# A change to a kernel

A Trainium2 kernel in raw Bass. Each change is traced through the code before it is run; then its result is given, and at the end why.

## The inputs

The reference program's inputs, by name, type and shape:

~~~text
x: float32 [32, 64, 256]
ctx_2048: float32 [32, 64, 256]
L0_attn_Wq: float32 [256, 256]
L0_attn_bq: float32 [256]
L0_attn_Wk: float32 [256, 256]
L0_attn_bk: float32 [256]
L0_attn_Wv: float32 [256, 256]
L0_attn_bv: float32 [256]
L0_xattn_W_q: float32 [64, 64]
L0_xattn_W_k: float32 [64, 64]
L0_xattn_W_v: float32 [64, 64]
L0_xattn_W_o: float32 [64, 64]
L0_ffn_gate_kernel: float32 [256, 8]
L0_ffn_w0_kernel: float32 [8, 256, 512]
L0_ffn_w1_kernel: float32 [8, 256, 512]
L0_ffn_wo_kernel: float32 [8, 512, 256]
~~~

## The kernel

This version passes the check below. Parts that the changes do not touch are left out, as marked.

~~~python
import concourse.bass as bass
from concourse import mybir
from contextlib import ExitStack
F32 = mybir.dt.float32
I32 = mybir.dt.int32
U32 = mybir.dt.uint32
F32R = mybir.dt.float32r
BF16 = mybir.dt.bfloat16
ALU = mybir.AluOpType
ACT = mybir.ActivationFunctionType
AX = mybir.AxisListType.X
NT = 16
D = 256
NE = 8
MLP = 512
CAP = 2048 + 128
NS = 39
RW = 260
SPLIT0, SPLIT, LAT = 20.0, 3.0, 0.15
PARTS = (("v", 0.6), ("p", 0.8), ("v", 0.4), ("t", 0.5), ("a", 0.5), ("t", 2.6), ("v", 1.1), ("p", 1.7), ("t", 1.05),
         ("v", 1.3), ("p", 1.2), ("a", 0.5), ("v", 0.6), ("t", 1.85), ("v", 0.6), ("t", 0.25), ("v", 0.3), ("v", 0.6),
         ("p", 0.8), ("v", 0.35), ("t", 1.3), ("a", 1.4), ("a", 1.4), ("t", 0.95), ("v", 1.3), ("a", 0.55), ("v", 0.6),
         ("t", 1.85), ("v", 0.5), ("p", 0.7), ("t", 0.9), ("v", 0.35), ("v", 0.6), ("p", 0.8), ("v", 0.35), ("t", 0.25),
         ("a", 0.3), ("t", 0.15), ("v", 0.1))
NEED = {2: ((2, 3),), 4: ((1, 5),), 6: ((2, 8), (2, 7), (3, 13)), 7: ((1, 8),), 9: ((1, 12),), 12: ((2, 13),),
        14: ((2, 14), (2, 15), (2, 16)), 19: ((4, 29),), 20: ((3, 23),), 21: ((1, 23),), 22: ((3, 27),),
        24: ((2, 24), (1, 26)), 26: ((2, 27),), 28: ((2, 28), (2, 30)), 36: ((1, 37),)}
GROUPS = ((0, 4), (4, 4), (8, 3), (11, 3), (14, 2))
NTOK = 2048
NEG4 = -4.0e9
EPS = 1e-5
C_ID, C_ROLL, C_UNROLL, C_LTRI, C_ONES = 0, 128, 256, 384, 512
C_MASK8, C_CAUSAL, C_REV, C_EBASE, C_LE, C_EIDX, C_PIDX, C_MHALF = 640, 648, 680, 688, 696, 760, 768, 769
CW = 770
W_QK, W_X, W_G, W_B = 0, 1024, 1536, 1552
WW = 1556
class Eng:
    def __init__(self, eng, sem):
        self.e, self.sem, self.n, self.seen = eng, sem, 0, {}
    def wait(self, *tags):
        for t in tags:
            if t is None:
                continue
            if isinstance(t, list):
                self.wait(*t)
                continue
            sem, val = t
            if self.seen.get(sem.name, 0) < val:
                self.e.wait_ge(sem, val)
                self.seen[sem.name] = val
    def done(self, ins):
        self.n += 1
        ins.then_inc(self.sem, 1)
        return (self.sem, self.n)
class Banks:
    def __init__(self, tensor):
        self.t, self.idle, self.last = tensor, list(range(8)), [None] * 8
    def take(self, eng):
        b = self.idle.pop(0)
        eng.wait(self.last[b])
        return b, self.t[:, b, :]
    def free(self, b, *tags):
        self.last[b] = list(tags)
        self.idle.append(b)
def bc(ap, axis, n):
    a = ap.unsqueeze(axis)
    shape = list(a.shape)
    shape[axis] = n
    return a.broadcast_to(shape)
def program(nc, x, ctx, wpack, cpack, ipack, bvrow, w0, w1, wo, out):
    es = ExitStack()
    with es:
        def sb(name, shape, dt=F32):
            return es.enter_context(nc.sbuf_tensor(name, shape, dt))
        def sem(name):
            return es.enter_context(nc.semaphore(name))
        XS = nc.dram_tensor("xs_scratch", (NE * CAP, RW), F32, kind="Internal").ap()
        WS_LO = nc.dram_tensor("lo_scratch", (3, 128, NE * 1024), BF16, kind="Internal").ap()
        PS = es.enter_context(nc.psum_tensor("ps", [128, 8, 512], F32))
        banks = Banks(PS)
        XF = sb("XF", [128, NT * D])
        X = XF[:, :].rearrange("p (i d) -> p i d", i=NT)
        CTX = sb("CTX", [128, 3, D])
        CP = sb("CP", [128, CW])
        IP = sb("IP", [128, 17], I32)
        WP = sb("WP", [128, WW])
        WH = [sb(n, [128, NE * 1024], F32R) for n in ("WH0", "WH1", "WHO")]
        FA = sb("FA", [128, 4096])
        FB = sb("FB", [128, 4096])
        WL = [t[:, :].bitcast(BF16) for t in (FA, FB, XF)]
        STG = sb("STG", [128, 3, 512])
        KBDF = FA[:, 0:2048]
        KBD = KBDF.rearrange("p (c h n) -> p c h n", c=2, h=8)
        QK = FA[:, 2048:3072].rearrange("p (r j n) -> p r j n", r=2, j=4)
        XT = FA[:, 3072:3584].rearrange("p (c n) -> p c n", c=4)
        WPV = FA[:, 3584:4096].rearrange("p (k m) -> p k m", k=2)
        S1 = FB[:, 0:512]
        BV = FB[:, 512:768]
        PT = FB[:, 1024:2048].rearrange("p (r n) -> p r n", r=2)
        VA = FB[:, 2048:2864].rearrange("p (r h d) -> p r h d", r=3, h=16)
        XN = FB[:, 2864:3376].rearrange("p (r d) -> p r d", r=2)
        OS = FB[:, 3376:3888].rearrange("p (r h d) -> p r h d", r=2, h=16)
        ST = sb("ST", [128, 6])
        MV = sb("MV", [128, NT, 3, 2])
        RS = sb("RS", [128, NT, 3, 2])
        M1 = sb("M1", [128, 2, 16])
        RD = sb("RD", [128, 2, 16])
        XN2F = sb("XN2F", [128, 4 * D])
        XN2 = XN2F[:, :].rearrange("p (r d) -> p r d", r=4)
        QT2 = sb("QT2", [128, 2, 128])
        KB2F = sb("KB2F", [128, 1024])
        KB2 = KB2F[:, :].rearrange("p (c h e) -> p c h e", c=4, h=4)
        VA2F = sb("VA2F", [128, 3 * 528])
        VA2 = VA2F[:, :].rearrange("p (r s h d) -> p r s h d", r=3, s=2, h=8)
        S2 = sb("S2", [128, 512])
        M2 = sb("M2", [128, 2, 8])
        PT2 = sb("PT2", [128, 2, 512])
        RD2 = sb("RD2", [128, 2, 8])
        AOF = sb("AOF", [128, 2 * D])
        AO = AOF[:, :].rearrange("p (r d) -> p r d", r=2)
        XA = sb("XA", [128, 8, RW])
        XT3 = sb("XT3", [128, 2, 128])
        L = sb("L", [128, NT, 8])
        G = sb("G", [128, 2, 11, 4, 8])
        G1 = sb("G1", [128, len(GROUPS), 6, 4])
        TE = sb("TE", [128, 48])
        WS = sb("WS", [128, 2, 4])
        ACC = sb("ACC", [128, NT + 1, 8])
        IDX = sb("IDX", [128, 2, NT], U32)
        TB = sb("TB", [128, 24, 8])
        TL = sb("TL", [128, 64])
        TI = sb("TI", [128, 4, 8], I32)
        TAB = sb("TAB", [128, 2], I32)
        PADROW = XA[:, 7, :]
        XG = VA2F[:, 0:6 * RW].rearrange("p (r n) -> p r n", r=6)
        XH = sb("XH", [128, 2, 128], F32R)
        XL = sb("XL", [128, 2, 128], F32R)
        GH = sb("GH", [128, 4, 128], F32R)
        GL = sb("GL", [128, 4, 128], F32R)
        XB = AOF[:, 0:128].bitcast(BF16).rearrange("p (k n) -> p k n", k=2)
        GB = AOF[:, 128:384].bitcast(BF16).rearrange("p (k n) -> p k n", k=4)
        SG = PT2
        GG = XN2F[:, :].rearrange("p (r n) -> p r n", r=2)
        Y = CTX
        def flat(ap):
            return ap.rearrange("p k n -> p (k n)")
        PE = Eng(nc.tensor, sem("s_pe"))
        AC = Eng(nc.scalar, sem("s_act"))
        DV = Eng(nc.vector, sem("s_dve"))
        PO = Eng(nc.gpsimd, sem("s_pool"))
        SP = Eng(nc.sync, sem("s_sp"))
        v, a, p, t_, s = nc.vector, nc.scalar, nc.gpsimd, nc.tensor, nc.sync
        T = {}
        def load(name, dst, src):
            q = sem("d_" + name)
            s.dma_start(dst, src).then_inc(q, 16)
            T[name] = (q, 16)
        def old(name, i):
            return T[name, i] if i is not None and i >= 0 else None
        def cp(c, n):
            return CP[:, c:c + n]
        ident, roll, unroll = cp(C_ID, 128), cp(C_ROLL, 128), cp(C_UNROLL, 128)
        xv = x.rearrange("(g j p) d -> g p j d", p=128, j=4)
        cv = ctx.rearrange("(i p) d -> i p d", p=128)
        load("x0", X[:, 0:4, :], xv[0])
        load("cp", CP[:, :], cpack)
        load("wp", WP[:, :], wpack[:, 0:WW])
        load("wv", FA[:, 3584:4096], wpack[:, WW:WW + 512])
        load("bv", BV[0:1, :], bvrow)
        for i in range(3):
            load(f"ctx{i}", CTX[:, i, :], cv[i])
        load("ip", IP[:, :], ipack)
        for g in range(1, 4):
            load(f"x{g}", X[:, 4 * g:4 * g + 4, :], xv[g])
        T["va1"] = PO.done(p.memset(VA[:, :, :, 16:17], 1.0))
        T["va2"] = PO.done(p.memset(VA2[:, :, :, :, 32:33], 1.0))
        T["kb2"] = PO.done(p.memset(KB2[:, :, :, :], 0.0))
        T["acc", -1] = PO.done(p.memset(ACC[:, 0, :], 0.0))
        T["xa0"] = PO.done(p.memset(XA[:, :, 256:RW], 0.0))
        T["pad0"] = PO.done(p.memset(PADROW[:, 0:256], 0.0))
        PO.wait(T["ip"], T["pad0"], T["xa0"])
        T["pad"] = PO.done(p.tensor_copy(PADROW[:, 259:260].bitcast(I32), IP[:, 16:17]))
        q_pad = sem("q_pad")
        q_out = [sem(f"q_out{i}") for i in range(NT)]
        AC.wait(T["pad"])
        a.dma_start(XS.rearrange("(e r) n -> r e n", e=NE)[0:128], bc(PADROW, 1, NE)).then_inc(q_pad, 16)
        a.dma_start(out[NTOK:NTOK + 128, :], PADROW[:, 0:D]).then_inc(q_pad, 16)
        T["padded"] = (q_pad, 32)
        PE.wait(T["cp"], T["bv"])
        b, bk = banks.take(PE)
        tag = PE.done(t_.matmul(bk[:, 0:D], CP[0:1, C_ONES:C_ONES + 128], BV[0:1, :], start=True, stop=True))
        DV.wait(tag)
        T["bvb"] = DV.done(v.tensor_copy(BV[:, :], bk[:, 0:D]))
        banks.free(b, T["bvb"])
        aggr = [None]
        def ln_stats(i, k, *deps):
            DV.wait(aggr[0], *deps)
            tag = DV.done(v.bn_stats(ST[:, :], X[:, i, :]))
            DV.wait(tag)
            aggr[0] = tag = DV.done(v.bn_aggr(MV[:, i, k, :], ST[:, :]))
            yield
            PO.wait(tag, T["cp"])
            tag = PO.done(p.tensor_scalar(RS[:, i, k, 0:1], MV[:, i, k, 1:2], EPS, None, ALU.add))
            PO.wait(tag)
            T["rs", i, k] = PO.done(p.tensor_tensor(RS[:, i, k, 1:2], RS[:, i, k, 0:1], cp(C_MHALF, 1), ALU.pow))
            yield
        def normed(dst, i, k, *deps):
            DV.wait(T["rs", i, k], *deps)
            return DV.done(v.tensor_scalar(dst, X[:, i, :], MV[:, i, k, 0:1], RS[:, i, k, 1:2],
                                           ALU.subtract, ALU.mult))
        def a0(i):
            yield from ln_stats(i, 0, T[f"x{i // 4}"])
        def a1(i):
            T["xn", i] = normed(XN[:, i % 2, :], i, 0, old("tr", i - 2))
            yield
        def a2(i):
            xn = XN[:, i % 2, :]
            b, bk = banks.take(PE)
            PE.wait(T["xn", i], T["cp"])
            for c, (k, m) in enumerate(((0, ident), (1, ident), (0, roll), (1, roll))):
                ins = t_.transpose(bk[:, c * 128:(c + 1) * 128], xn[:, k * 128:(k + 1) * 128], m)
            T["tr", i] = PE.done(ins)
            yield
            AC.wait(T["tr", i], old("qkv", i - 1))
            T["xt", i] = AC.done(a.copy(flat(XT), bk))
            banks.free(b, T["xt", i])
            yield
        def a3(i):
            xt, r = XT, i % 2
            PE.wait(T["xt", i], T["wp"], T["wv"])
            b, bk = banks.take(PE)
            for j in range(4):
                c = j % 2
                for k in range(2):
                    o = W_QK + k * 512 + (j // 2) * 256 + c * 128
                    ins = t_.matmul(bk[:, j * 128:(j + 1) * 128], WP[:, o:o + 128], xt[:, 2 * c + k, :],
                                    start=(k == 0), stop=(k == 1))
            qk = PE.done(ins)
            b2, bk2 = banks.take(PE)
            for c in range(2):
                for k in range(2):
                    ins = t_.matmul(bk2[:, c * 128:(c + 1) * 128], xt[:, 2 * c + k, :], WPV[:, k, c * 128:(c + 1) * 128],
                                    start=(k == 0), stop=(k == 1))
            T["qkv", i] = PE.done(ins)
            yield
            DV.wait(qk, T["wp"], old("s1", i - 2), old("kbd", i - 2))
            T["qk", i] = DV.done(v.tensor_tensor(QK[:, r, :, :], bk.rearrange("p (j n) -> p j n", j=4),
                                                 bc(WP[:, W_B:W_B + 4], 2, 128), ALU.add))
            banks.free(b, T["qk", i])
            DV.wait(T["qkv", i], T["bvb"], T["va1"], old("pv", i - 3))
            T["va", i] = DV.done(v.tensor_tensor(VA[:, i % 3, :, 0:16],
                                                 bk2[:, 0:D].rearrange("p (h d) -> p h d", h=16),
                                                 BV[:, :].rearrange("p (h d) -> p h d", h=16), ALU.add))
            banks.free(b2, T["va", i])
            yield
            PO.wait(T["qk", i], T["cp"], old("s1", i - 1))
            for c in range(2):
                T["kbd", i] = PO.done(p.tensor_tensor(KBD[:, c, :, :], bc(QK[:, r, 2 + c, :], 1, 8),
                                                      bc(cp(C_MASK8, 8), 2, 128), ALU.mult))
            yield
        def a4(i):
            r = i % 2
            b, bk = banks.take(PE)
            PE.wait(T["qk", i], T["kbd", i])
            for c in range(2):
                for w in range(4):
                    ins = t_.matmul(bk[32 * w:32 * w + 32, c * 256:(c + 1) * 256], QK[:, r, c, 32 * w:32 * w + 32],
                                    KBD[:, c, :, 32 * w:32 * w + 32], start=True, stop=True)
            T["s1", i] = PE.done(ins)
            yield
            s1 = S1.rearrange("p (h k) -> p h k", h=16)
            DV.wait(T["s1", i], old("pt", i - 1))
            tag = DV.done(v.tensor_tensor(s1, bk.rearrange("p (h k) -> p h k", h=16),
                                          bc(cp(C_CAUSAL, 32), 1, 16), ALU.add))
            banks.free(b, tag)
            DV.wait(tag, old("sub", i - 1))
            tag = DV.done(v.tensor_reduce(M1[:, r, :], s1, AX, ALU.max))
            yield
            PO.wait(tag)
            T["sub", i] = PO.done(p.tensor_tensor(s1, s1, bc(M1[:, r, :], 2, 32), ALU.subtract))
            yield
            AC.wait(T["sub", i])
            T["exp", i] = AC.done(a.activation(S1, S1, ACT.Exp, scale=0.25))
            yield
        def a5(i):
            DV.wait(T["exp", i], old("pv", i - 2))
            T["pt", i] = DV.done(v.transpose(PT[:, i % 2, :], S1))
            yield
        def a6(i):
            r = i % 2
            b, bk = banks.take(PE)
            PE.wait(T["pt", i], T["va", i])
            for h in range(16):
                for w in range(4):
# ... lines 295 to 299 left out
            o = bk[:, 0:272].rearrange("p (h d) -> p h d", h=16)
            DV.wait(T["pv", i], old("os", i - 2))
            tag = DV.done(v.reciprocal(RD[:, r, :], o[:, :, 16]))
            DV.wait(tag, old("perm", i - 2), old("x2a", i - 2))
# ... lines 304 to 306 left out
        def a7(i):
# ... lines 308 to 312 left out
            yield
            PO.wait(T["os", i], T["xn", i])
            T["x2a", i] = PO.done(p.tensor_tensor(X[:, i, 0:128], X[:, i, 0:128],
                                                  OS[:, r, 0:8, :].rearrange("p h d -> p (h d)"), ALU.add))
            DV.wait(T["perm", i], T["xn", i])
            tag = DV.done(v.tensor_tensor(X[:, i, 128:256], X[:, i, 128:256], bk[:, 0:128], ALU.add))
            banks.free(b, tag)
            yield
            yield from ln_stats(i, 1, tag, T["x2a", i])
        def a8(i):
            T["xn2", i] = normed(XN2[:, i % 4, :], i, 1, old("df", i - 4))
            yield
        def a9(i):
            r = i % 2
            xn2 = XN2[:, i % 4, :]
            PE.wait(T["xn2", i], T[f"ctx{i}"], T["wp"])
            b, bk = banks.take(PE)
            for c in range(2):
                t_.matmul(bk[:, 256 + c * 128:256 + (c + 1) * 128], CTX[:, i % 3, c * 128:(c + 1) * 128],
                          WP[:, W_X + 128:W_X + 256], start=True, stop=True)
            for c in range(2):
                ins = t_.matmul(bk[:, c * 128:(c + 1) * 128], xn2[:, c * 128:(c + 1) * 128],
                                WP[:, W_X:W_X + 128], start=True, stop=True)
            qk2 = PE.done(ins)
            b2, bk2 = banks.take(PE)
            v2 = PE.done(t_.matmul(bk2[:, 0:256], WP[:, W_X + 256:W_X + 384], CTX[:, i % 3, :],
                                   start=True, stop=True))
            T["qkv2", i] = v2
            yield
            AC.wait(qk2, T["kb2"], old("s2", i - 1))
            T["qt2", i] = AC.done(a.copy(QT2[:, :, :].rearrange("p c n -> p (c n)"), bk[:, 0:256]))
            for h in range(4):
                q = slice(32 * h, 32 * h + 32)
                T["kbd2", i] = AC.done(a.copy(KB2[q, :, h, :],
                                              bk[q, 256:512].rearrange("p (cb e) -> p cb e", cb=4)))
            banks.free(b, T["kbd2", i])
            yield
            AC.wait(v2, T["va2"], old("pv2", i - 3))
            AC.done(a.copy(VA2[:, i % 3, 0, :, 0:32], bk2[:, 0:256].rearrange("p (h d) -> p h d", h=8)))
            for w in range(4):
                o = 32 * (w ^ 1)
                T["vv2", i] = AC.done(a.copy(VA2[32 * w:32 * w + 32, i % 3, 1, :, 0:32],
                                             bk2[o:o + 32, 0:256].rearrange("p (h d) -> p h d", h=8)))
            banks.free(b2, T["vv2", i])
            yield
        def b0(i):
            r = i % 2
            b, bk = banks.take(PE)
            PE.wait(T["qt2", i], T["kbd2", i])
            for c in range(2):
                for bb in range(2):
                    ins = t_.matmul(bk[64 * bb:64 * bb + 64, c * 256:(c + 1) * 256],
                                    QT2[:, c, 64 * bb:64 * bb + 64],
                                    KB2[:, 2 * c + bb, :, :].rearrange("p h e -> p (h e)"), start=True, stop=True)
            T["s2", i] = PE.done(ins)
            yield
            sv = bk.rearrange("p (h e) -> p h e", h=8)
            DV.wait(T["s2", i], old("sub2", i - 2))
            tag = DV.done(v.tensor_reduce(M2[:, r, :], sv, AX, ALU.max))
            DV.wait(tag, old("pt2", i - 1))
            T["sub2", i] = DV.done(v.tensor_tensor(S2[:, :].rearrange("p (h e) -> p h e", h=8), sv,
                                                   bc(M2[:, r, :], 2, 64), ALU.subtract))
            banks.free(b, T["sub2", i])
            yield
            AC.wait(T["sub2", i])
            T["exp2", i] = AC.done(a.activation(S2[:, :], S2[:, :], ACT.Exp, scale=32.0 ** -0.5))
            yield
        def b1(i):
            DV.wait(T["exp2", i], old("pv2", i - 2))
            T["pt2", i] = DV.done(v.transpose(PT2[:, i % 2, :], S2[:, :]))
            yield
        def b2(i):
            r = i % 2
            b, bk = banks.take(PE)
            PE.wait(T["pt2", i], T["vv2", i])
            for h in range(8):
                for e2 in range(2):
                    for w in range(4):
                        q = slice(32 * w, 32 * w + 32)
                        ins = t_.matmul(bk[q, h * 33:(h + 1) * 33],
                                        PT2[q, r, h * 64 + e2 * 32:h * 64 + e2 * 32 + 32],
# ... lines 394 to 403 left out
            yield
            PO.wait(T["ao", i])
            T["df", i] = PO.done(p.tensor_tensor(AO[:, r, :], XN2[:, i % 4, :], AO[:, r, :], ALU.subtract))
            yield
# ... lines 408 to 421 left out
        def b4(i):
            T["xn3", i] = normed(XA[:, i % 8, 0:D], i, 2, old("scat", owner(i - 8)), T["xa0"],
                                     T["padded"] if i == 7 else None)
            yield
        def b5(i):
            b, bk = banks.take(PE)
            PE.wait(T["xn3", i])
            for k in range(2):
                ins = t_.transpose(bk[:, k * 128:(k + 1) * 128], XA[:, i % 8, k * 128:(k + 1) * 128], ident)
            tag = PE.done(ins)
            yield
            AC.wait(tag, old("lg", i - 1))
            T["xt3", i] = AC.done(a.copy(flat(XT3[:, :, :]), bk[:, 0:256]))
            banks.free(b, T["xt3", i])
            yield
        def b6(i):
            b, bk = banks.take(PE)
            PE.wait(T["xt3", i])
            for k in range(2):
                ins = t_.matmul(bk[:, 0:8], XT3[:, k, :], WP[:, W_G + 8 * k:W_G + 8 * k + 8],
                                start=(k == 0), stop=(k == 1))
            T["lg", i] = PE.done(ins)
            yield
            DV.wait(T["lg", i])
            T["l", i] = DV.done(v.tensor_copy(L[:, i, :], bk[:, 0:8]))
            banks.free(b, T["l", i])
            yield
        q_sc = [sem(f"q_sc{g}") for g in range(len(GROUPS))]
        def dv(ins_waits, make):
            DV.wait(*ins_waits)
            return DV.done(make())
        def owner(i):
            return next((g for g, (o, n) in enumerate(GROUPS) if o <= i < o + n), None)
        def chosen(lg, m, eq, c, r, sel, n, dep):
            yield "v", 0.1
            tag = dv([dep], lambda: v.tensor_reduce(m, lg, AX, ALU.max))
            yield "v", 0.1
            tag = dv([tag], lambda: v.tensor_tensor(eq, lg, bc(m, 2, 8), ALU.is_equal))
            yield "v", 0.1
            tag = dv([tag], lambda: v.tensor_tensor(c, eq, bc(cp(C_REV, 8), 1, n), ALU.mult))
            yield "v", 0.1
            tag = dv([tag], lambda: v.tensor_reduce(r, c, AX, ALU.max))
            yield "v", 0.1
            tag = dv([tag], lambda: v.tensor_tensor(sel, c, bc(r, 2, 8), ALU.is_equal))
            return tag
        def route(g):
# ... lines 468 to 476 left out
            r1 = xa[:, :, 258]
            PO.wait(T["ip"], T["xa0"], T["padded"], old("scat", owner(o - 8)))
            tok = PO.done(p.tensor_copy(xa[:, :, 259].bitcast(I32), IP[:, o:o + n]))
            DV.wait(T["xa0"], T["padded"], old("scat", owner(o - 8)))
# ... lines 481 to 515 left out
            yield "v", 0.1
            tag = dv([tag], lambda: v.tensor_reduce(pp, tts, AX, ALU.add))
            yield "v", 0.1
            idx = dv([tag], lambda: v.tensor_copy(IDX[:, :, o:o + n], pp))
            T["scat", g] = (q_sc[g], 32 * n)
            for j in range(n):
                for k in range(2):
                    yield "p", 1.05
                    PO.wait(tok, w2t, idx, T["xn3", o + n - 1])
                    p.indirect_dma_start(XS, bass.IndirectOffsetOnAxis(IDX[:, k, o + j:o + j + 1], 0),
                                         xa[:, j, :], None).then_inc(q_sc[g], 16)
        srcs = (w0.rearrange("e (k p) m -> e p k m", p=128), w1.rearrange("e (k p) m -> e p k m", p=128),
                wo.rearrange("e (j p) d -> e p j d", p=128))
        q_ld = [sem(f"q_ld{k}") for k in range(3)]
        q_lo = [sem(f"q_lo{k}") for k in range(3)]
        NP = 48
        def piece(n):
            w, c = (2, 0, 1)[n // 16], n % 16
            return w, c, slice(512 * c, 512 * c + 512), STG[:, n % 3, :]
        def split(n):
            if 0 <= n - 2 < NP:
                w, c, cols, st = piece(n - 2)
                lo = st.bitcast(BF16)[:, 0:512]
                DV.wait(T["wh", n - 2])
                tag = DV.done(v.tensor_tensor(lo, st, WH[w][:, cols].bitcast(F32), ALU.subtract))
                SP.wait(tag)
                s.dma_start(WS_LO[w, :, cols], lo).then_inc(q_lo[(n - 2) % 3], 16)
                T["lo", n - 2] = (q_lo[(n - 2) % 3], 16 * ((n - 2) // 3 + 1))
            if 0 <= n - 1 < NP:
                w, c, cols, st = piece(n - 1)
                AC.wait(T["ld", n - 1])
                T["wh", n - 1] = AC.done(a.copy(WH[w][:, cols], st))
            if n < NP:
                w, c, cols, st = piece(n)
                src = srcs[w][c // 2]
                h = c % 2
                SP.wait(old("lo", n - 3))
                if w < 2:
                    ins = s.dma_start(st, src[:, h, :])
                else:
                    ins = s.dma_start(st.rearrange("p (j d) -> p j d", j=2), src[:, 2 * h:2 * h + 2, :])
                ins.then_inc(q_ld[n % 3], 16)
                T["ld", n] = (q_ld[n % 3], 16 * (n // 3 + 1))
        stages = [a0, a1, a2, a3, a4, a5, a6, a7, a8, a9, b0, b1, b2, b3, b4, b5, b6]
        def tile(i):
            for stage in stages:
# ... lines 562 to 565 left out
                if stage is a7 and i == NT - 1:
                    SP.wait(*[T[n, i] for n in ("qkv", "s1", "pv", "os", "perm", "x2a")])
                    for w, t in ((0, FA), (1, FB)):
                        SP.wait(*[T["lo", n] for n in range(16 * w + 16, 16 * w + 32)])
                        load(f"wl{w}", t[:, :].bitcast(BF16), WS_LO[w])
                if stage is b4 and i % 4 == 3:
                    SP.wait(*[T["xn3", k] for k in range(i - 3, i + 1)], *[T["out", k] for k in range(i - 3, i + 1)],
                            *[T["lo", n] for n in range(i - 3, i + 1)])
                    cols = slice(512 * (i - 3), 512 * (i + 1))
                    load(f"wl2_{i}", WL[2][:, cols], WS_LO[2, :, cols])
        ways = {i: tile(i) for i in range(NT)}
        at = {i: (0, 9.0 + 3.0 * (i // 4)) for i in ways}
        ended, free = {}, dict.fromkeys("vpta", 0.0)
        n_split, t_split, routes, routed = 0, SPLIT0, {}, 0
        def ready(i):
            k, t = at[i]
            for d, q in NEED.get(k, ()):
                if i >= d:
                    if (i - d, q) not in ended:
                        return None
                    t = max(t, ended[i - d, q])
            if k == 34 and i >= 8 and ("scat", owner(i - 8)) not in T:
                return None
            if PARTS[k][0] == "t" and len(banks.idle) < (2 if k in (5, 20) else 1):
                return None
            return max(t, free[PARTS[k][0]])
        while ways or routes or n_split < NP + 2:
            can = [(t, i, "tile") for i in ways if (t := ready(i)) is not None]
            if n_split < NP + 2:
                can.append((max(t_split, free["v"]), -1, "split"))
            for g, (way, e, dur, t) in routes.items():
                if e != "t" or banks.idle:
                    can.append((max(t, free[e]), -2, ("route", g)))
            t, i, what = min(can, key=lambda c: c[:2])
            if what == "tile":
                k = at[i][0]
                e, dur = PARTS[k]
                next(ways[i])
                free[e] = t + dur
                ended[i, k] = t + dur + LAT
                at[i] = (k + 1, t + dur + LAT)
                if k + 1 == len(PARTS):
                    assert next(ways.pop(i), 0) == 0
                    while routed < len(GROUPS) and all(
                            (j, len(PARTS) - 1) in ended for j in range(sum(GROUPS[routed]))):
                        way = route(routed)
                        routes[routed] = (way, *next(way), t + dur + LAT)
                        routed += 1
            elif what == "split":
                split(n_split)
                n_split += 1
                free["v"] = t + 0.6
                free["a"] = max(free["a"], t) + 0.5
                t_split = t + SPLIT
            else:
                way, e, dur, _ = routes.pop(what[1])
                free[e] = t + dur
                nxt = next(way, None)
                if nxt:
                    routes[what[1]] = (way, *nxt, t + dur + LAT)
        b, bk = banks.take(PE)
        PE.wait(T["acc", NT - 1])
        tag = PE.done(t_.matmul(bk[:, 0:8], cp(C_ONES, 128), ACC[:, NT, :], start=True, stop=True))
        tb = [TB[:, k, :] for k in range(24)]
        n = tb[0]
# ... lines 631 to 633 left out
        c, cumi, cex, ge, oh, t3, t4 = tb[1:8]
        tag = dv([nt], lambda: v.tensor_scalar(nu, n, 127.0, None, ALU.add))
        tag = dv([tag], lambda: v.tensor_scalar(sh, nu, 7, None, ALU.logical_shift_right))
        tag = dv([tag], lambda: v.tensor_copy(c, sh))
        CL = TB[:, 16:24, :]
        tag = dv([tag], lambda: v.tensor_tensor(CL, bc(c, 1, 8), cp(C_LE, 64).rearrange("p (f e) -> p f e", f=8),
                                                ALU.mult))
        tag = dv([tag], lambda: v.tensor_reduce(cumi, CL, AX, ALU.add))
        tag = dv([tag], lambda: v.tensor_tensor(cex, cumi, c, ALU.subtract))
        pidx = cp(C_PIDX, 1)
# ... lines 644 to 659 left out
        b, bk = banks.take(PE)
# ... lines 661 to 667 left out
        SP.wait(T["tab"], T["padded"], *[T["scat", g] for g in range(len(GROUPS))])
        PE.wait(T["tab"], T["wh", NP - 1], *[T[n] for n in ("wl0", "wl1", "wl2_3", "wl2_7", "wl2_11", "wl2_15")])
        def f0(j):
            SP.wait(old("add", j - 6))
            row = s.value_load(TAB[j:j + 1, 1:2], min_val=0, max_val=NE * CAP - 128)
            s.dma_start(XG[:, j % 6, :], XS[bass.ds(row, 128), :]).then_inc(q_xg[j % 6], 16)
            T["xg", j] = (q_xg[j % 6], 16 * (j // 6 + 1))
# ... lines 675 to 721 left out
        def f4(j):
# ... lines 723 to 735 left out
            t3 = DV.done(v.tensor_tensor(ws[:, 2:3], ws[:, 0:1], ws[:, 1:2], ALU.add))
            AC.wait(T["y", j], t3, old("add", j - 3))
            T["yw", j] = tag = AC.done(a.mul(Y[:, j % 3, :], bk[:, 0:D], ws[:, 2:3]))
            banks.free(b, tag)
            PO.wait(tag, T["xg", j], T["padded"], *[T["out", i] for i in range(NT)], old("add", j - 1))
            p.indirect_dma_start(out, bass.IndirectOffsetOnAxis(XG[:, j % 6, 259:260].bitcast(U32), 0),
                                 Y[:, j % 3, :], None, compute_op=ALU.add).then_inc(q_add, 16)
            T["add", j] = (q_add, 16 * (j + 1))
        fst = [f0, None, f1_, f2, f3, f4]
        for it in range(NS + len(fst)):
            for k in reversed(range(len(fst))):
                if fst[k] is not None and 0 <= it - k < NS:
                    fst[k](it - k)
        s.wait_ge(q_add, 16 * NS)
        SP.wait(T["padded"], *[T["out", i] for i in range(NT)])
def constants():
    import numpy as np
    c = np.zeros((128, CW), np.float32)
    r = np.arange(128)
    nat = (r // 64) * 64 + (r % 64 + 16) % 64
    c[:, C_ID:C_ID + 128] = np.eye(128)
    c[nat, C_ROLL + r] = 1.0
    c[r, C_UNROLL + nat] = 1.0
    c[:, C_LTRI:C_LTRI + 128] = r[:, None] < r[None, :]
    c[:, C_ONES:C_ONES + 128] = 1.0
    c[:, C_MASK8:C_MASK8 + 8] = (r // 16)[:, None] == np.arange(8)
    c[:, C_CAUSAL:C_CAUSAL + 32] = np.where(np.arange(32)[None, :] > (r % 32)[:, None], NEG4, 0.0)
    c[:, C_REV:C_REV + 8] = 8 - np.arange(8)
    c[:, C_EBASE:C_EBASE + 8] = CAP * np.arange(8) + 128
    c[:, C_LE:C_LE + 64] = (np.arange(8)[None, :] <= np.arange(8)[:, None]).reshape(1, 64)
    c[:, C_EIDX:C_EIDX + 8] = np.arange(8)
    c[:, C_PIDX] = r
    c[:, C_MHALF] = -0.5
    ip = np.concatenate([np.arange(NTOK).reshape(16, 128).T, NTOK + r[:, None]], axis=1).astype(np.int32)
    return c, np.ascontiguousarray(ip)
def kernel(**inputs):
    import numpy as np
    import concourse.bacc as bacc
    from concourse import mybir as mb
    from concourse.bass_utils import run_bass_kernel_spmd as run
    f = {k: np.asarray(a) for k, a in inputs.items()}
    wp = np.zeros((128, WW + 512), np.float32)
    qk = np.concatenate([f["L0_attn_Wq"].T, f["L0_attn_Wk"].T], axis=1)
    wp[:, W_QK:W_QK + 1024] = qk.reshape(2, 128, 512).transpose(1, 0, 2).reshape(128, 1024)
    wp[:, WW:] = f["L0_attn_Wv"].T.reshape(2, 128, 256).transpose(1, 0, 2).reshape(128, 512)
    for k, w in enumerate((f["L0_xattn_W_" + n].T for n in "qkvo")):
        o = W_X + 128 * k
        wp[0:64, o:o + 64] = w
        wp[64:128, o + 64:o + 128] = w
    wp[:, W_G:W_G + 16] = f["L0_ffn_gate_kernel"].reshape(2, 128, 8).transpose(1, 0, 2).reshape(128, 16)
    for k, n in enumerate(("L0_attn_bq", "L0_attn_bk")):
        wp[:, W_B + 2 * k:W_B + 2 * k + 2] = f[n].reshape(2, 128).T
    cpk, ipk = constants()
    arrays = {
        "x": f["x"].reshape(NTOK, D), "ctx": f["ctx_2048"].reshape(NTOK, D), "wpack": wp, "cpack": cpk, "ipack": ipk,
        "bvrow": f["L0_attn_bv"].reshape(1, D), "w0": f["L0_ffn_w0_kernel"], "w1": f["L0_ffn_w1_kernel"],
        "wo": f["L0_ffn_wo_kernel"],
    }
    arrays = {"in_" + k: np.ascontiguousarray(a) for k, a in arrays.items()}
    nc = bacc.Bacc("TRN2", target_bir_lowering=False, num_devices=1)
    args = [nc.dram_tensor(k, a.shape, mb.dt.from_np(a.dtype), kind="ExternalInput").ap() for k, a in arrays.items()]
    o = nc.dram_tensor("out_0", (NTOK + 128, D), mb.dt.float32, kind="ExternalOutput").ap()
    program(nc, *args, o)
    r = run(nc, [arrays], core_ids=[0])
    return r.results[0]["out_0"][0:NTOK].reshape(32, 64, D)
~~~

## The check

Each version is built for the chip and then run in the instruction-level simulator with its race detector on. The run must end, and the outputs must be finite and agree with the reference within bounds. A version can fail by a data race, a semaphore race, a deadlock, NaN or inf, wrong values, a read of memory that it has not written, or a refusal by the build. The simulator fills memory that was never written with NaN and refuses most reads of bytes that still belong to an earlier tile. The race detector takes semaphore waits and drains, with what follows from them, as order. Queue order serves between TensorE's matmuls and transposes, except in the row-tile case below; on another engine it does not order a compute instruction's write after an earlier compute instruction's read, whatever the distance. It also counts as data races, when nothing orders them, two engines on one PSUM bank and 32-partition quadrant, reads included; two matmuls from different row tiles of one tiling mode into one bank and quadrant; and two Pool instructions in which different Q7 cores both read or both write the same 16 partitions, the cores being counted from each operand's start partition. A wait on an engine's compute instruction covers its earlier compute instructions. Most reads of SBUF or PSUM bytes last written under another tensor's name are refused, padding included.

## Change 1, to the kernel above

~~~diff
--- before.py
+++ after.py
@@ -16,24 +16,26 @@
 CAP = 2048 + 128
 NS = 39
 RW = 260
-SPLIT0, SPLIT, LAT = 20.0, 3.0, 0.15
-PARTS = (("v", 0.6), ("p", 0.8), ("v", 0.4), ("t", 0.5), ("a", 0.5), ("t", 2.6), ("v", 1.1), ("p", 1.7), ("t", 1.05),
-         ("v", 1.3), ("p", 1.2), ("a", 0.5), ("v", 0.6), ("t", 1.85), ("v", 0.6), ("t", 0.25), ("v", 0.3), ("v", 0.6),
-         ("p", 0.8), ("v", 0.35), ("t", 1.3), ("a", 1.4), ("a", 1.4), ("t", 0.95), ("v", 1.3), ("a", 0.55), ("v", 0.6),
-         ("t", 1.85), ("v", 0.5), ("p", 0.7), ("t", 0.9), ("v", 0.35), ("v", 0.6), ("p", 0.8), ("v", 0.35), ("t", 0.25),
+SPLIT0, SPLIT, LAT, POOL = 20.0, 2.5, 0.2, 2
+PARTS = (("v", 0.6), ("p", 0.8), ("v", 0.4), ("t", 0.5), ("a", 0.6), ("t", 2.6), ("a", 1.0), ("v", 0.75), ("t", 1.0),
+         ("v", 1.3), ("p", 1.0), ("a", 0.55), ("v", 0.6), ("t", 1.6), ("v", 0.6), ("t", 0.25), ("v", 0.25), ("v", 0.6),
+         ("p", 0.8), ("v", 0.35), ("t", 1.75), ("a", 0.55), ("a", 1.35), ("t", 0.9), ("v", 1.3), ("a", 0.55), ("v", 0.6),
+         ("t", 2.0), ("v", 0.6), ("p", 0.7), ("t", 0.5), ("v", 0.35), ("v", 0.6), ("p", 0.8), ("v", 0.35), ("t", 0.25),
          ("a", 0.3), ("t", 0.15), ("v", 0.1))
-NEED = {2: ((2, 3),), 4: ((1, 5),), 6: ((2, 8), (2, 7), (3, 13)), 7: ((1, 8),), 9: ((1, 12),), 12: ((2, 13),),
-        14: ((2, 14), (2, 15), (2, 16)), 19: ((4, 29),), 20: ((3, 23),), 21: ((1, 23),), 22: ((3, 27),),
-        24: ((2, 24), (1, 26)), 26: ((2, 27),), 28: ((2, 28), (2, 30)), 36: ((1, 37),)}
+ALSO = {16: ("p", 0.45)}
+SIDE = (6, 22)
+NEED = {2: ((2, 3),), 4: ((2, 5),), 6: ((2, 8),), 7: ((2, 8), (3, 13)), 8: ((0, 6),), 9: ((1, 12),), 12: ((2, 13),),
+        14: ((2, 14), (2, 15), (2, 16)), 19: ((4, 29),), 20: ((3, 23),), 21: ((2, 23),), 22: ((3, 27),),
+        24: ((2, 24), (1, 26)), 26: ((2, 27),), 27: ((0, 22),), 28: ((2, 28), (2, 30)), 36: ((1, 37),)}
 GROUPS = ((0, 4), (4, 4), (8, 3), (11, 3), (14, 2))
 NTOK = 2048
 NEG4 = -4.0e9
 EPS = 1e-5
 C_ID, C_ROLL, C_UNROLL, C_LTRI, C_ONES = 0, 128, 256, 384, 512
-C_MASK8, C_CAUSAL, C_REV, C_EBASE, C_LE, C_EIDX, C_PIDX, C_MHALF = 640, 648, 680, 688, 696, 760, 768, 769
-CW = 770
+C_MASK2, C_CAUSAL, C_REV, C_EBASE, C_LE, C_EIDX, C_PIDX, C_MHALF = 640, 642, 674, 682, 690, 754, 762, 763
+CW = 764
 W_QK, W_X, W_G, W_B = 0, 1024, 1536, 1552
-WW = 1556
+WW = 1558
 class Eng:
     def __init__(self, eng, sem):
         self.e, self.sem, self.n, self.seen = eng, sem, 0, {}
@@ -89,10 +91,9 @@
         FB = sb("FB", [128, 4096])
         WL = [t[:, :].bitcast(BF16) for t in (FA, FB, XF)]
         STG = sb("STG", [128, 3, 512])
-        KBDF = FA[:, 0:2048]
-        KBD = KBDF.rearrange("p (c h n) -> p c h n", c=2, h=8)
-        QK = FA[:, 2048:3072].rearrange("p (r j n) -> p r j n", r=2, j=4)
-        XT = FA[:, 3072:3584].rearrange("p (c n) -> p c n", c=4)
+        KP = FA[:, 0:1024].rearrange("p (r c h n) -> p r c h n", r=2, c=2, h=2)
+        QT = FA[:, 1024:1536].rearrange("p (r c n) -> p r c n", r=2, c=2)
+        XT = FA[:, 1536:2560].rearrange("p (r c n) -> p r c n", r=2, c=4)
         WPV = FA[:, 3584:4096].rearrange("p (k m) -> p k m", k=2)
         S1 = FB[:, 0:512]
         BV = FB[:, 512:768]
@@ -107,9 +108,7 @@
         RD = sb("RD", [128, 2, 16])
         XN2F = sb("XN2F", [128, 4 * D])
         XN2 = XN2F[:, :].rearrange("p (r d) -> p r d", r=4)
-        QT2 = sb("QT2", [128, 2, 128])
-        KB2F = sb("KB2F", [128, 1024])
-        KB2 = KB2F[:, :].rearrange("p (c h e) -> p c h e", c=4, h=4)
+        QK2 = sb("QK2", [128, 2, 2, 2, 128])
         VA2F = sb("VA2F", [128, 3 * 528])
         VA2 = VA2F[:, :].rearrange("p (r s h d) -> p r s h d", r=3, s=2, h=8)
         S2 = sb("S2", [128, 512])
@@ -174,7 +173,6 @@
             load(f"x{g}", X[:, 4 * g:4 * g + 4, :], xv[g])
         T["va1"] = PO.done(p.memset(VA[:, :, :, 16:17], 1.0))
         T["va2"] = PO.done(p.memset(VA2[:, :, :, :, 32:33], 1.0))
-        T["kb2"] = PO.done(p.memset(KB2[:, :, :, :], 0.0))
         T["acc", -1] = PO.done(p.memset(ACC[:, 0, :], 0.0))
         T["xa0"] = PO.done(p.memset(XA[:, :, 256:RW], 0.0))
         T["pad0"] = PO.done(p.memset(PADROW[:, 0:256], 0.0))
@@ -221,51 +219,54 @@
                 ins = t_.transpose(bk[:, c * 128:(c + 1) * 128], xn[:, k * 128:(k + 1) * 128], m)
             T["tr", i] = PE.done(ins)
             yield
-            AC.wait(T["tr", i], old("qkv", i - 1))
-            T["xt", i] = AC.done(a.copy(flat(XT), bk))
+            AC.wait(T["tr", i], old("qkv", i - 2))
+            T["xt", i] = AC.done(a.copy(flat(XT[:, i % 2, :, :]), bk))
             banks.free(b, T["xt", i])
             yield
         def a3(i):
-            xt, r = XT, i % 2
+            xt, r = XT[:, i % 2, :, :], i % 2
             PE.wait(T["xt", i], T["wp"], T["wv"])
             b, bk = banks.take(PE)
-            for j in range(4):
-                c = j % 2
+            b2, bk2 = banks.take(PE)
+            for j, at_ in ((2, bk[:, 0:128]), (3, bk[:, 128:256]), (0, bk2[:, 256:384]), (1, bk2[:, 384:512])):
                 for k in range(2):
-                    o = W_QK + k * 512 + (j // 2) * 256 + c * 128
-                    ins = t_.matmul(bk[:, j * 128:(j + 1) * 128], WP[:, o:o + 128], xt[:, 2 * c + k, :],
-                                    start=(k == 0), stop=(k == 1))
-            qk = PE.done(ins)
-            b2, bk2 = banks.take(PE)
+                    o = W_QK + k * 512 + j * 128
+                    ins = t_.matmul(at_, WP[:, o:o + 128], xt[:, 2 * (j % 2) + k, :], start=(k == 0), stop=(k == 1))
+                if j == 3:
+                    kk = PE.done(ins)
             for c in range(2):
                 for k in range(2):
                     ins = t_.matmul(bk2[:, c * 128:(c + 1) * 128], xt[:, 2 * c + k, :], WPV[:, k, c * 128:(c + 1) * 128],
                                     start=(k == 0), stop=(k == 1))
             T["qkv", i] = PE.done(ins)
             yield
-            DV.wait(qk, T["wp"], old("s1", i - 2), old("kbd", i - 2))
-            T["qk", i] = DV.done(v.tensor_tensor(QK[:, r, :, :], bk.rearrange("p (j n) -> p j n", j=4),
-                                                 bc(WP[:, W_B:W_B + 4], 2, 128), ALU.add))
-            banks.free(b, T["qk", i])
-            DV.wait(T["qkv", i], T["bvb"], T["va1"], old("pv", i - 3))
+            AC.wait(kk, T["wp"], T["cp"], old("s1", i - 2))
+            for c in range(2):
+                for h in range(2):
+                    o = W_B + 2 + 2 * c + h
+                    T["kp", i] = AC.done(a.activation(KP[:, r, c, h, :], bk[:, c * 128:(c + 1) * 128], ACT.Identity,
+                                                      bias=WP[:, o:o + 1], scale=cp(C_MASK2 + h, 1)))
+            banks.free(b, T["kp", i])
+            yield
+            DV.wait(T["qkv", i], T["wp"], old("s1", i - 2))
+            T["qt", i] = DV.done(v.tensor_tensor(QT[:, r, :, :], bk2[:, 256:512].rearrange("p (c n) -> p c n", c=2),
+                                                 bc(WP[:, W_B:W_B + 2], 2, 128), ALU.add))
+            DV.wait(T["bvb"], T["va1"], old("pv", i - 3))
             T["va", i] = DV.done(v.tensor_tensor(VA[:, i % 3, :, 0:16],
                                                  bk2[:, 0:D].rearrange("p (h d) -> p h d", h=16),
                                                  BV[:, :].rearrange("p (h d) -> p h d", h=16), ALU.add))
-            banks.free(b2, T["va", i])
-            yield
-            PO.wait(T["qk", i], T["cp"], old("s1", i - 1))
-            for c in range(2):
-                T["kbd", i] = PO.done(p.tensor_tensor(KBD[:, c, :, :], bc(QK[:, r, 2 + c, :], 1, 8),
-                                                      bc(cp(C_MASK8, 8), 2, 128), ALU.mult))
+            banks.free(b2, T["qt", i], T["va", i])
             yield
         def a4(i):
             r = i % 2
             b, bk = banks.take(PE)
-            PE.wait(T["qk", i], T["kbd", i])
+            PE.wait(T["qt", i], T["kp", i])
             for c in range(2):
-                for w in range(4):
-                    ins = t_.matmul(bk[32 * w:32 * w + 32, c * 256:(c + 1) * 256], QK[:, r, c, 32 * w:32 * w + 32],
-                                    KBD[:, c, :, 32 * w:32 * w + 32], start=True, stop=True)
+                for q in range(4):
+                    p_, o = slice(32 * q, 32 * q + 32), 256 * c + 64 * q
+                    for w in range(4):
+                        n_ = slice(32 * w, 32 * w + 32)
+                        ins = t_.matmul(bk[n_, o:o + 64], QT[p_, r, c, n_], KP[p_, r, c, :, n_], start=True, stop=True)
             T["s1", i] = PE.done(ins)
             yield
             s1 = S1.rearrange("p (h k) -> p h k", h=16)
@@ -339,13 +340,9 @@
                                    start=True, stop=True))
             T["qkv2", i] = v2
             yield
-            AC.wait(qk2, T["kb2"], old("s2", i - 1))
-            T["qt2", i] = AC.done(a.copy(QT2[:, :, :].rearrange("p c n -> p (c n)"), bk[:, 0:256]))
-            for h in range(4):
-                q = slice(32 * h, 32 * h + 32)
-                T["kbd2", i] = AC.done(a.copy(KB2[q, :, h, :],
-                                              bk[q, 256:512].rearrange("p (cb e) -> p cb e", cb=4)))
-            banks.free(b, T["kbd2", i])
+            AC.wait(qk2, old("s2", i - 2))
+            T["qk2", i] = AC.done(a.copy(QK2[:, r, :, :, :].rearrange("p j c n -> p (j c n)"), bk))
+            banks.free(b, T["qk2", i])
             yield
             AC.wait(v2, T["va2"], old("pv2", i - 3))
             AC.done(a.copy(VA2[:, i % 3, 0, :, 0:32], bk2[:, 0:256].rearrange("p (h d) -> p h d", h=8)))
@@ -358,12 +355,13 @@
         def b0(i):
             r = i % 2
             b, bk = banks.take(PE)
-            PE.wait(T["qt2", i], T["kbd2", i])
-            for c in range(2):
+            PE.wait(T["qk2", i])
+            for h in range(8):
+                c, p_ = h // 4, slice(32 * (h % 4), 32 * (h % 4) + 32)
                 for bb in range(2):
-                    ins = t_.matmul(bk[64 * bb:64 * bb + 64, c * 256:(c + 1) * 256],
-                                    QT2[:, c, 64 * bb:64 * bb + 64],
-                                    KB2[:, 2 * c + bb, :, :].rearrange("p h e -> p (h e)"), start=True, stop=True)
+                    n_ = slice(64 * bb, 64 * bb + 64)
+                    ins = t_.matmul(bk[n_, h * 64:(h + 1) * 64], QK2[p_, r, 0, c, n_], QK2[p_, r, 1, c, n_],
+                                    start=True, stop=True)
             T["s2", i] = PE.done(ins)
             yield
             sv = bk.rearrange("p (h e) -> p h e", h=8)
@@ -536,8 +534,9 @@
             if 0 <= n - 2 < NP:
                 w, c, cols, st = piece(n - 2)
                 lo = st.bitcast(BF16)[:, 0:512]
-                DV.wait(T["wh", n - 2])
-                tag = DV.done(v.tensor_tensor(lo, st, WH[w][:, cols].bitcast(F32), ALU.subtract))
+                E, en = (PO, p) if n % POOL == 0 else (DV, v)
+                E.wait(T["wh", n - 2])
+                tag = E.done(en.tensor_tensor(lo, st, WH[w][:, cols].bitcast(F32), ALU.subtract))
                 SP.wait(tag)
                 s.dma_start(WS_LO[w, :, cols], lo).then_inc(q_lo[(n - 2) % 3], 16)
                 T["lo", n - 2] = (q_lo[(n - 2) % 3], 16 * ((n - 2) // 3 + 1))
@@ -592,7 +591,7 @@
         while ways or routes or n_split < NP + 2:
             can = [(t, i, "tile") for i in ways if (t := ready(i)) is not None]
             if n_split < NP + 2:
-                can.append((max(t_split, free["v"]), -1, "split"))
+                can.append((max(t_split, free["p" if n_split % POOL == 0 else "v"]), -1, "split"))
             for g, (way, e, dur, t) in routes.items():
                 if e != "t" or banks.idle:
                     can.append((max(t, free[e]), -2, ("route", g)))
@@ -603,7 +602,10 @@
                 next(ways[i])
                 free[e] = t + dur
                 ended[i, k] = t + dur + LAT
-                at[i] = (k + 1, t + dur + LAT)
+                at[i] = (k + 1, t if k in SIDE else t + dur + LAT)
+                if k in ALSO:
+                    e, dur = ALSO[k]
+                    free[e] = max(free[e], t) + dur
                 if k + 1 == len(PARTS):
                     assert next(ways.pop(i), 0) == 0
                     while routed < len(GROUPS) and all(
@@ -613,9 +615,10 @@
                         routed += 1
             elif what == "split":
                 split(n_split)
+                e, dur = ("p", 1.2) if n_split % POOL == 0 else ("v", 0.6)
+                free[e] = max(free[e], t) + dur
+                free["a"] = max(free["a"], t) + 0.5
                 n_split += 1
-                free["v"] = t + 0.6
-                free["a"] = max(free["a"], t) + 0.5
                 t_split = t + SPLIT
             else:
                 way, e, dur, _ = routes.pop(what[1])
@@ -758,7 +761,7 @@
     c[r, C_UNROLL + nat] = 1.0
     c[:, C_LTRI:C_LTRI + 128] = r[:, None] < r[None, :]
     c[:, C_ONES:C_ONES + 128] = 1.0
-    c[:, C_MASK8:C_MASK8 + 8] = (r // 16)[:, None] == np.arange(8)
+    c[:, C_MASK2:C_MASK2 + 2] = (r // 16 % 2)[:, None] == np.arange(2)
     c[:, C_CAUSAL:C_CAUSAL + 32] = np.where(np.arange(32)[None, :] > (r % 32)[:, None], NEG4, 0.0)
     c[:, C_REV:C_REV + 8] = 8 - np.arange(8)
     c[:, C_EBASE:C_EBASE + 8] = CAP * np.arange(8) + 128
@@ -783,8 +786,12 @@
         wp[0:64, o:o + 64] = w
         wp[64:128, o + 64:o + 128] = w
     wp[:, W_G:W_G + 16] = f["L0_ffn_gate_kernel"].reshape(2, 128, 8).transpose(1, 0, 2).reshape(128, 16)
-    for k, n in enumerate(("L0_attn_bq", "L0_attn_bk")):
-        wp[:, W_B + 2 * k:W_B + 2 * k + 2] = f[n].reshape(2, 128).T
+    wp[:, W_B:W_B + 2] = f["L0_attn_bq"].reshape(2, 128).T
+    half = np.arange(128) // 16 % 2
+    for c in range(2):
+        for h in range(2):
+            rows = np.nonzero(half == h)[0]
+            wp[rows, W_B + 2 + 2 * c + h] = f["L0_attn_bk"][128 * c + rows]
     cpk, ipk = constants()
     arrays = {
         "x": f["x"].reshape(NTOK, D), "ctx": f["ctx_2048"].reshape(NTOK, D), "wpack": wp, "cpack": cpk, "ipack": ipk,
~~~

### Trace

1. The hunks, in order.
   - Constants: `SPLIT`, `LAT`, `POOL`, `PARTS`, `ALSO`, `SIDE`, `NEED`. `C_MASK8` becomes `C_MASK2`, later offsets move down by 6, `CW` is 764 and `WW` is 1558.
   - FA views: `KBD` and `QK` go; `KP` (two slots), `QT` (two slots) and a two-slot `XT` arrive.
   - `QT2` and `KB2F` go; `QK2` [128,2,2,2,128] arrives. The memset `T["kb2"]` goes.
   - a2: XT is double-buffered, with the wait on "qkv" i-2.
   - a3: K goes to one bank; Q shares the second bank with V. ScalarE writes KP; VectorE writes QT and VA.
   - a4: 32 matmuls with 32-partition operands into one bank.
   - a9: one ScalarE copy into QK2. b0: 16 matmuls with 32-partition operands into one bank.
   - split: GpSimd does every second subtraction; the planner charges follow.
   - Host: a two-column mask and a half-masked `bk` bias.

2. Constants. C_MASK2 covers 640–641, CAUSAL 642–673, REV 674–681, EBASE 682–689, LE 690–753, EIDX 754–761, PIDX 762 and MHALF 763, so CW = 764 is exact. The bias uses `W_B + 2 + 2 * c + h`, at most 1552 + 5 = 1557, inside WW = 1558. The V weights are loaded from `wpack[:, WW:WW + 512]` and the host writes `wp[:, WW:]`, so both ends move together.

3. FA layout. KP takes 2·2·2·128 = 1024 columns (0–1023). QT takes 512 (1024–1535) and XT takes 1024 (1536–2559). WPV stays at 3584–4095, so nothing overlaps. Does the late load into FA still follow every reader? It waits for "qkv" 15, the last reader of XT and WPV, and "s1" 15, the last reader of KP and QT. PE waits cover earlier instructions, so the earlier tiles are included. QK2 has 1024 columns against the 256 + 1024 removed, so space shrinks.

4. a2 and a3 reuse. Tile 2 writes XT slot 0 after `old("qkv", i - 2)`, tile 0's last read. KP slot 0 is rewritten by tile 2 after "s1" 0, and QT likewise. For tile 15, slot 1 waits on tile 13. These are the right distances for two slots.

5. a3 banks. The order is j = 2, 3 into bk, then j = 0, 1 into `bk2[:, 256:512]`, then V into `bk2[:, 0:256]`. `kk` is taken at j == 3, after which nothing in a3 writes bk. ScalarE reading bk while PE fills bk2 touches two different banks. VectorE reads bk2 only after `T["qkv", i]`, the last write there. Each accumulation pair is finished before the next start, so a later start clears no open group. `banks.free(b2, T["qt", i], T["va", i])` names both readers. This closes clean.

6. KP values. Activation gives Identity(scale·k + bias). The mask in `cp(C_MASK2 + h, 1)` zeroes the other half and the host bias is zero there too, so KP holds the biased K or 0. Per-partition pointers for scale and bias are legal on ScalarE. With `o = 256 * c + 64 * q`, head 8c + 2q + h lands at 32 times its number, matching the `S1` view. Arithmetic is right.

7. a4 placement on the array. The code is `t_.matmul(bk[n_, o:o + 64], QT[p_, r, c, n_], KP[p_, r, c, :, n_], start=True, stop=True)` with `p_` = partitions 32q to 32q+31 and `n_` = 32w to 32w+31. Operands start at partition 32q, so the row tile is q; the output starts at 32w, so the column tile is w. For c = 0:
   - q = 0, w = 0: row tile 0, bank b, quadrant 0, columns 0–63.
   - q = 0, w = 1, 2, 3: quadrants 1, 2, 3.
   - q = 1, w = 0: row tile 1, bank b, quadrant 0, columns 64–127.
   
   Can two row tiles reach one bank and quadrant with nothing ordering them? Yes: the first and fifth matmuls do. No wait stands between the matmuls: `PE.wait(T["qt", i], T["kp", i])` comes before the loops, and `done` comes after all 32. Middle (c = 0, q = 2) and last (c = 1, q = 3, columns 448–511) trips meet the same quadrants from row tiles 2 and 3.

8. Could disjoint columns rescue step 7? The Trainium skill's PSUM page says different row tiles cannot access one bank at the same time and that software must synchronise them. It measured two TensorE writes from different row tiles of one tiling mode into one bank and quadrant raising the collision error, and the remedy is phrased by bank and quadrant, not address. All 32 matmuls are one 32×32 mode. In the version before, KBD was block-diagonal over all 128 partitions, so QK and KBD used the full row height and had only column tiles. The check also excepts row tiles from queue order. This is a data race, met at tile 0.

9. b0. `p_ = slice(32 * (h % 4), ...)`, `n_` = 64bb to 64bb+63, output `bk[n_, h * 64:(h + 1) * 64]`. h = 0, bb = 0 is row tile 0 into quadrants 0–1; h = 1, bb = 0 is row tile 1 into the same quadrants and bank. `PE.wait(T["qk2", i])` stands in front, and no wait stands between the matmuls. It is a second race of the same sort, later in time. The values are right otherwise: QK2 slot j = 0 holds Q, and j = 1 holds K with 64 keys per batch half.

10. a9. The copy waits on qk2 and `old("s2", i - 2)`, right for two slots, and writes every column of QK2 before b0 reads it. The removed "kb2" wait guarded only the removed memset.

11. Planner. Part 8 may be planned beside 6 and 7, but `next(ways[i])` still issues parts in order, and each wait names a tag already recorded. NEED 4 (2,5), 6 (2,8), 7 (2,8) and (3,13), 21 (2,23) and 22 (3,27) cover the `old` lookups printed. No cycle of waits appears.

12. split on GpSimd. `E.wait(T["wh", n - 2])` precedes it, and T["wh"] itself followed the load. All operands are in SBUF from partition 0 over 128 partitions, so each Q7 core keeps its own partitions. The store waits `SP.wait(tag)`, and the reload waits "lo" n-3. The output packs into the first half of its own input, at or behind the element read, as on VectorE. It closes.

13. Lines of f1_, route and tile are partly left out; nothing above rests on them. The fault certain on every schedule and met first is step 7, then step 9. No build rule shown refuses 32-partition operands starting at 0, 32, 64 or 96. The forecast is that the race detector stops this version in the score matmuls of a4, where row tiles 0 and 1 write one bank and quadrant unordered.

Verdict before the run: it fails with a data race (chance of passing: 4 in 100).

### Result

The version failed with a data race.

~~~text
PsumBankConflict: PSUM bank conflict (core 0): PE WRITE(ps) and the earlier PE WRITE(ps) both use PSUM bank 7, partitions 0-31, and nothing orders them: the earlier instruction is PE instruction #34 and engine PE is only synchronized with PE instructions through #21. PSUM collision: two Tensor Engine matmuls from different row tiles (stationary operands at SBUF partitions 0 and 32, tiling mode 32x32) write the same PSUM bank quadrant (partitions 0-31 and 0-31) without ordering. The PE array runs different row tiles of one tiling mode concurrently; on trn2 this is NRT error 1004 (PSUM_COLLISION) at 4 or more fp32 columns per matmul and silently wrong sums at 1-2 columns.
Prior Instruction I-233 :  PE Matmult wait:S[s_act]>=6 out=[dt.float32@ps_set+3584:[[4096, 32], [1, 64]]] in=[dt.float32@FA_set:[[4096, 32], [128, 2], [1, 32]], dt.float32@FA_set+1024:[[4096, 32], [1, 32]]] start_tensor_calc=True stop_tensor_calc=True tile_size=(32, 32) tile_position=(0, 0) 
Current Instruction I-237 :  PE Matmult out=[dt.float32@ps_set+3648:[[4096, 32], [1, 64]]] in=[dt.float32@FA_set+131072:[[4096, 32], [128, 2], [1, 32]], dt.float32@FA_set+132096:[[4096, 32], [1, 32]]] start_tensor_calc=True stop_tensor_calc=True tile_size=(32, 32) tile_position=(32, 0) 
~~~

## Trying a fix

Step 7 found it. Prior I-233 writes bank 7, partitions 0-31, from row tile 0 (`q = 0`, c = 0, w = 0); current I-237 writes that quadrant 64 columns further from row tile 32 (`q = 1`). PE is synchronised only through #21, before #34. Completion waits between row tiles supply the order; step 9's b0 needs them too.

~~~diff
--- before.py
+++ after.py
@@ -262,11 +262,14 @@
             b, bk = banks.take(PE)
             PE.wait(T["qt", i], T["kp", i])
-            for c in range(2):
-                for q in range(4):
+            tag = None
+            for q in range(4):
+                PE.wait(tag)
+                for c in range(2):
                     p_, o = slice(32 * q, 32 * q + 32), 256 * c + 64 * q
                     for w in range(4):
                         n_ = slice(32 * w, 32 * w + 32)
                         ins = t_.matmul(bk[n_, o:o + 64], QT[p_, r, c, n_], KP[p_, r, c, :, n_], start=True, stop=True)
-            T["s1", i] = PE.done(ins)
+                tag = PE.done(ins)
+            T["s1", i] = tag
             yield
             s1 = S1.rearrange("p (h k) -> p h k", h=16)
@@ -357,11 +360,16 @@
             b, bk = banks.take(PE)
             PE.wait(T["qk2", i])
-            for h in range(8):
-                c, p_ = h // 4, slice(32 * (h % 4), 32 * (h % 4) + 32)
-                for bb in range(2):
-                    n_ = slice(64 * bb, 64 * bb + 64)
-                    ins = t_.matmul(bk[n_, h * 64:(h + 1) * 64], QK2[p_, r, 0, c, n_], QK2[p_, r, 1, c, n_],
-                                    start=True, stop=True)
-            T["s2", i] = PE.done(ins)
+            tag = None
+            for q in range(4):
+                PE.wait(tag)
+                p_ = slice(32 * q, 32 * q + 32)
+                for c in range(2):
+                    h = 4 * c + q
+                    for bb in range(2):
+                        n_ = slice(64 * bb, 64 * bb + 64)
+                        ins = t_.matmul(bk[n_, h * 64:(h + 1) * 64], QK2[p_, r, 0, c, n_], QK2[p_, r, 1, c, n_],
+                                        start=True, stop=True)
+                tag = PE.done(ins)
+            T["s2", i] = tag
             yield
             sv = bk.rearrange("p (h e) -> p h e", h=8)
~~~

Each row tile's matmuls now finish before the next row tile starts, in a4 and b0; the wait on the last one covers the earlier ones. Every output column is still written once. Each call adds three PE increments, and every wait names an earlier instruction, so no cycle arises. Bank and SBUF counts stay. The residual risk is a second fault after instruction #34, in the new buffers or the Pool subtraction, which steps 10 to 12 make unlikely. Chance of passing: 86 in 100.

The patched version passed the check.

The run confirms that the waits in a4 and b0 satisfy the race detector and that the outputs agree; the patched version was not run on a chip. The patch cures the fault and keeps the 32-partition operands. It gives up overlap between row tiles, including between their matmuls into different quadrants. The b0 hunk was not run alone, so no run shows that b0 raced; no other printed place needs it.

## Why change 1 failed

The rule that decides is in the message, and the Trainium skill's PSUM page agrees: two row tiles of one tiling mode may not write one PSUM bank and quadrant at the same time, and software must synchronise them. In the earlier kernel a4 used `KBD` over all 128 partitions, and b0 used `KB2` likewise, hence column tiles only in both. A chip would be harmed: the page measured error 1004 at four or more fp32 columns, and these matmuls have 64.

The trace in hindsight. The forecast was right. Step 7 decided it, naming the first and fifth matmuls; step 8 closed the escape by disjoint columns.

Step 11 is false where it says "Part 8 may be planned beside 6 and 7". `SIDE = (6, 22)` lets part 7 start beside part 6, while part 8 starts after part 7 and, by `8: ((0, 6),)`, after part 6 too. The verdict did not use it.

Tile 0 as first meeting place is likely: the bank in the message is the eighth taken, and the wait on `s_act` for 6 fits a4(0). Step 9's second race, in b0, follows from the same rule; the patched version orders it with `PE.wait(tag)`. That pass also supports steps 3 to 6, 10 and 12, and step 11's finding of no cycle of waits, in the simulator.

To carry over. When a change swaps full-height matmuls for ones on operand slices of 32 or 64 partitions, list row tile, bank and quadrant of each output. Two row tiles of one tiling mode meeting in one bank and quadrant need a completion wait or an explicit drain between them, even on disjoint columns.
